# Recommendation model: embedding bag sums, two MLPs, pairwise dots, sigmoid

A Trainium2 kernel in raw Bass, and a series of changes to it. Each change is traced through the code, then its result is given.

The first block gathers embedding rows by indirect DMA, sums them per bag into `sums`, and runs the bottom MLP and the dense share of top layer 0 into `dense_out` and `dense_part`. The second block works through 16 groups of 256 samples, two tiles each: the gpsimd queue gathers bag sums into zeroed `bags`, the tensor engine transposes them (T), forms pairwise dots (Z), transposes the pairs (R) and runs the top MLP (M and P). The tensor, scalar and vector engines walk the same list `order` through `rounds`, in which `LEAD` makes T, Z and R steps run one or two groups ahead of the MLP. PSUM buffers `p_t` and `p_m` have two banks each, and counting semaphores such as `s_tfree`, `s_rlo`, `s_sum` and `s_mfree` release a bank to its next writer.

## The inputs

The reference program's inputs, by name, type and shape:

~~~text
r_lS_o: int32 [26, 4096]
r_lS_i: int32 [26, 4096]
L0_rec_dense_x: float32 [4096, 13]
L0_rec_emb_w: float32 [26, 6250, 128]
L0_rec_bot_w0: float32 [512, 13]
L0_rec_bot_b0: float32 [512]
L0_rec_bot_w1: float32 [256, 512]
L0_rec_bot_b1: float32 [256]
L0_rec_bot_w2: float32 [128, 256]
L0_rec_bot_b2: float32 [128]
L0_rec_top_w0: float32 [1024, 479]
L0_rec_top_b0: float32 [1024]
L0_rec_top_w1: float32 [1024, 1024]
L0_rec_top_b1: float32 [1024]
L0_rec_top_w2: float32 [512, 1024]
L0_rec_top_b2: float32 [512]
L0_rec_top_w3: float32 [256, 512]
L0_rec_top_b3: float32 [256]
L0_rec_top_w4: float32 [1, 256]
L0_rec_top_b4: float32 [1]
~~~

## The kernel

This version passes the check below. Parts that the changes do not touch are left out, as marked.

~~~python
import concourse.bass as bass
from concourse import mybir
from contextlib import ExitStack
import numpy as np
P = 128
TABLES = 26
BATCH = 4096
ROWS = 6250
D = 128
J = BATCH // P
TILES = BATCH // P
NF = TABLES + 1
SHIFTS = NF // 2
PAIRS = NF * SHIFTS
NONE = 1 << 20
TREE = BATCH.bit_length() - 1
DENSE = 13
BOT = [512, 256, 128]
TOP = [1024, 1024, 512, 256]
HALF = 12, 14
MB = 256
STEPS = BATCH // MB
ND = 15
NB = 256
GROUPS = BATCH // NB
CHUNK = 1024
CHUNKS = STEPS
PAIR_CHUNK = 13
SHORT = PAIRS - 2 * P
JQ = 8
QUARTERS = 4
class Chain:
    def __init__(self, engine, sem):
        self.engine, self.sem, self.base, self.n = engine, sem, 0, 0
    def round(self, r, per_round, before):
        self.base, self.n = r * per_round + before, 0
    def did(self, ins):
        self.n += 1
        ins.then_inc(self.sem, 1)
    def settle(self):
        self.engine.wait_ge(self.sem, self.base + self.n)
    def step(self, ins):
        self.did(ins)
        self.settle()
def view(t, offset, dims, partitions=P, start=0):
    whole = t[:]
    width = whole.ap[0][0]
    return bass.AP(whole.tensor, whole.offset + start * width + offset,
                   [[width, partitions]] + [list(d) for d in dims])
def rec_kernel(nc, offsets, indices, dense_t, emb, bw0, bw1, bw2, bbias, tw0x, tws, tw4, tbias, tb4, out):
# ... lines 51 to 54 left out
    ALU = mybir.AluOpType
    ACT = mybir.ActivationFunctionType
    AX = mybir.AxisListType
    sums = nc.dram_tensor("sums", [TABLES * BATCH, D], f32).ap()
    last_row = nc.dram_tensor("last_row", [TILES, P, TABLES], i32).ap()
    dense_out = nc.dram_tensor("dense_out", [P, BATCH], f32).ap()
    dense_part = nc.dram_tensor("dense_part", [STEPS, P, 8, MB], f32).ap()
    sums_v = sums.rearrange("(t p j) d -> t p (j d)", p=P, j=J)
    ctx = ExitStack()
    with ctx:
        def sb(name, shape, dt, c=ctx):
            return c.enter_context(nc.sbuf_tensor(name, shape, dt))
        def pb(name, shape, dt, c=ctx):
            return c.enter_context(nc.psum_tensor(name, shape, dt))
        def sem(name):
            return ctx.enter_context(nc.semaphore(name))
# ... lines 71 to 87 left out
        with ExitStack() as one:
# ... lines 89 to 140 left out
            def _(sp):
                idx_v = indices.rearrange("t (p j) -> p t j", j=J)
                for n, tables in enumerate((slice(0, 2), slice(2, TABLES))):
                    sp.dma_start(idx_raw[:, tables, :], idx_v[:, tables, :]).then_inc(s_idx[n], 16)
                sp.dma_start(off_i[:], offsets).then_inc(s_off, 16)
                sp.dma_start(bw0_sb[:], bw0).then_inc(s_bw, 16)
                sp.dma_start(bw1_sb[:], bw1.rearrange("(k p) o -> p k o", p=P)).then_inc(s_bw, 16)
                sp.dma_start(bw2_sb[:], bw2.rearrange("(k p) o -> p k o", p=P)).then_inc(s_bw, 16)
                sp.dma_start(bbias_sb[:], bbias).then_inc(s_bw, 16)
                sp.dma_start(bias_sb[:], tbias).then_inc(s_w0, 16)
                sp.dma_start(w4_sb[:], tw4).then_inc(s_w0, 16)
                sp.dma_start(b4_sb[:], tb4).then_inc(s_w0, 16)
                sp.dma_start(w0x_sb[:], tw0x).then_inc(s_w0, 16)
                sp.wait_ge(s_last, 1)
                sp.dma_start(last_row.rearrange("i p t -> p i t"), last_i[:]).then_inc(s_lasto, 16)
                sp.wait_ge(s_starts_i, 2)
                sp.wait_ge(s_lasto, 16)
                def stores(r, u):
                    for c in range(QUARTERS):
                        sp.wait_ge(s_summed[u], r * QUARTERS + c + 1)
                        sp.dma_start(sums_v[bass.ds(r * 2 + u, 1), :, bass.ts(c, JQ * D)].rearrange("a p n -> p (a n)"),
                                     rows[u][:, bass.ts(c, JQ), :].rearrange("p j d -> p (j d)")).then_inc(s_stored[u][c], 16)
                def pair(r, mlp):
                    for u in range(2):
                        if mlp:
                            step = r * 2 + u
                            if not isinstance(step, int) or step > 0:
                                sp.wait_ge(s_wlo, step)
                            sp.dma_start(w_raw[:], tws[bass.ds(step * P, P), :]).then_inc(s_wraw, 16)
                            if not isinstance(step, int) or step > 0:
                                sp.wait_ge(s_mm, step * ND)
                            sp.dma_start(xd[:], dense_t[:, bass.ds(step * MB, MB)]).then_inc(s_xd, 16)
                        stores(r, u)
                pair(0, True)
                with sp.Fori(1, STEPS // 2) as r:
                    pair(r, True)
                with sp.Fori(STEPS // 2, TABLES // 2) as r:
                    pair(r, False)
                sp.wait_ge(s_xo, 16 * STEPS)
                for u in range(2):
                    sp.wait_ge(s_part[u], 16 * 4 * STEPS)
                sp.wait_ge(s_w0, 64)
                for u in range(2):
                    for c in range(QUARTERS):
                        sp.wait_ge(s_stored[u][c], 16 * (TABLES // 2))
            @block.gpsimd
            def _(pool):
                pool.iota(table_base[:], pattern=[[ROWS, TABLES], [0, J]], base=0, channel_multiplier=0,
                          allow_small_or_imprecise_dtypes=True).then_inc(s_pool, 1)
                pool.iota(last_base[:], pattern=[[BATCH, TABLES]], base=-1, channel_multiplier=0,
                          allow_small_or_imprecise_dtypes=True).then_inc(s_pool, 1)
                pool.iota(column[:], pattern=[[1, P]], base=0, channel_multiplier=0,
                          allow_small_or_imprecise_dtypes=True).then_inc(s_pool, 1)
                pool.memset(ident[:], 0.0).then_inc(s_ident, 1)
                pool.memset(before[:], 1.0).then_inc(s_ident, 1)
                pool.memset(upto[:], 1.0).then_inc(s_ident, 1)
                pool.wait_ge(s_ident, 3)
                pool.affine_select(out=ident[:], in_=ident[:], compare_op=ALU.not_equal, fill=1.0,
                                   base=0, pattern=[[-1, P]], channel_multiplier=1).then_inc(s_masks, 1)
                pool.affine_select(out=before[:], in_=before[:], compare_op=ALU.is_gt, fill=0.0,
                                   base=0, pattern=[[1, P]], channel_multiplier=-1).then_inc(s_masks, 1)
                pool.affine_select(out=upto[:], in_=upto[:], compare_op=ALU.is_ge, fill=0.0,
                                   base=0, pattern=[[1, P]], channel_multiplier=-1).then_inc(s_masks, 1)
                def gather(r, u):
                    pool.wait_ge(s_idxnow[u], r + 1)
                    for j in range(J):
                        if j % JQ == 0 and not isinstance(r, int):
                            pool.wait_ge(s_stored[u][j // JQ], r * 16)
                            pool.sem_inc(s_filling, 1)
                        pool.indirect_dma_start(
                            out=rows[u][:, j, :], out_offset=None, in_=emb,
                            in_offset=bass.IndirectOffsetOnAxis(ap=idx_now[u][:, j:j + 1], axis=0)).then_inc(s_rows[u][j // JQ], 16)
                gather(0, 0)
                gather(0, 1)
                with pool.Fori(1, TABLES // 2) as r:
                    gather(r, 0)
                    gather(r, 1)
            @block.scalar
            def _(act):
                def dense_step(t):
                    if not isinstance(t, int) or t > 0:
                        act.wait_ge(s_xo, t * 16)
                    for n in range(7):
                        dst = hb0[:, n, :] if n < 4 else hb1[:, n - 4, :] if n < 6 else xo[:]
                        act.wait_ge(s_mm, t * ND + n + 1)
                        nc.scalar.activation(dst, p_mlp[:, n % 2, 0:MB], ACT.Relu,
                                             bias=bbias_sb[:, n:n + 1]).then_inc(s_ev, 1)
                    act.wait_ge(s_ev, t * ND + 7)
                    act.dma_start(dense_out[:, bass.ds(t * MB, MB)], xo[:]).then_inc(s_xo, 16)
                    for o in range(8):
                        n, u = 7 + o, o % 2
                        act.wait_ge(s_mm, t * ND + n + 1)
                        if o >= 2 or not isinstance(t, int) or t > 0:
                            act.wait_ge(s_part[u], (t * 4 + o // 2) * 16)
                        nc.scalar.activation(part[u][:], p_mlp[:, n % 2, 0:MB], ACT.Identity,
                                             bias=bias_sb[:, o:o + 1]).then_inc(s_ev, 1)
                        act.wait_ge(s_ev, t * ND + n + 1)
                        act.dma_start(dense_part[bass.ds(t, 1), :, o, :].rearrange("a p n -> p (a n)"), part[u][:]
                                      ).then_inc(s_part[u], 16)
                def split_hi(t):
                    act.wait_ge(s_wraw, t * 16 + 16)
                    nc.scalar.activation(w_hi[:, bass.ds(t, 1), :].rearrange("p a n -> p (a n)"), w_raw[:],
                                         ACT.Copy).then_inc(s_whi, 1)
                act.wait_ge(s_bw, 64)
                act.wait_ge(s_w0, 64)
                split_hi(0)
                dense_step(0)
                with act.Fori(1, STEPS) as t:
                    split_hi(t)
                    dense_step(t)
            @block.vector
            def _(dve):
                chain = Chain(dve, s_chain)
                dve.wait_ge(s_pool, 3)
                for n, tables in enumerate((slice(0, 2), slice(2, TABLES))):
                    dve.wait_ge(s_idx[n], 16)
                    raw, work = idx_raw[:, tables, :], idx_work[:, tables, :]
# ... lines 258 to 268 left out
                def every(t, start, step):
                    return t[:, start:BATCH:step]
# ... lines 271 to 288 left out
                chain.step(nc.vector.scalar_tensor_tensor(end_s[:], end_s[:], float(-NONE), holds[:], ALU.add, ALU.mult))
                chain.step(nc.vector.tensor_scalar(start_i[:], first_s[:], float(NONE), None, ALU.add))
                nc.vector.scalar_tensor_tensor(last_i[:].rearrange("p i t -> p t i"), end_s[:], float(NONE),
                                               last_base[:].unsqueeze(2).to_broadcast([P, TABLES, TILES]),
                                               ALU.add, ALU.add).then_inc(s_last, 1)
                whole_i = idx_work[:].bitcast(i32)
                chain.step(nc.vector.tensor_scalar(whole_i, start_i[:], J.bit_length() - 1, None, ALU.arith_shift_right))
                nc.vector.tensor_copy(start_hi[:], whole_i).then_inc(s_starts_i, 1)
                chain.step(nc.vector.tensor_scalar(start_i[:], start_i[:], J - 1, None, ALU.bitwise_and))
                nc.vector.tensor_copy(start_lo[:], start_i[:]).then_inc(s_starts_i, 1)
                dve.wait_ge(s_starts_i, 2)
# ... lines 300 to 318 left out
                def table(r, u):
                    t = r * 2 + u
                    last_round = isinstance(r, int) and r == TABLES // 2 - 1
                    for j in range(1, J):
                        if j == 1 or j % JQ == 0:
                            dve.wait_ge(s_rows[u][j // JQ], (r + 1) * (16 * JQ))
                        if j == J - JQ and not last_round:
                            nc.vector.tensor_copy(idx_now[u][:],
                                                  idx_raw[:, bass.ds(t + 2, 1), :].rearrange("p a j -> p (a j)")
# ... lines 328 to 334 left out
                    for j in range(J):
                        ins = nc.vector.scalar_tensor_tensor(rows[u][:, j, :], p_carry[:], begun[:, j:j + 1],
                                                             rows[u][:, j, :], ALU.mult, ALU.add)
                        if j % JQ == JQ - 1:
                            ins.then_inc(s_summed[u], 1)
                    if not (last_round and u == 1):
                        hot(t + 1)
                        dve.wait_ge(s_summed[u], (r + 1) * QUARTERS)
                        runs(t + 1)
                def split_lo(t):
                    dve.wait_ge(s_whi, t + 1)
                    nc.vector.tensor_tensor(w_lo[:, bass.ds(t, 1), :].rearrange("p a n -> p (a n)"), w_raw[:],
                                            w_hi[:, bass.ds(t, 1), :].rearrange("p a n -> p (a n)").bitcast(f32),
                                            ALU.subtract).then_inc(s_wlo, 1)
# ... lines 349 to 352 left out
                for start, stop in ((0, STEPS // 2), (STEPS // 2, TABLES // 2 - 1)):
                    with dve.Fori(start, stop) as r:
                        chain.round(r, per_round, chained)
                        for u in range(2):
# ... lines 357 to 364 left out
            def _(pe):
                pe.wait_ge(s_tree, 1)
                pe.wait_ge(s_masks, 3)
                for n in range(4):
                    if n >= 2:
                        pe.wait_ge(s_trc, n - 1)
                    src = first if n % 2 == 0 else end
                    for m in range(16):
                        i = 16 * (n // 2) + m
# ... lines 374 to 376 left out
                def runs(t):
                    pe.wait_ge(s_hot, (t + 1) * 2)
                    for i in range(TILES):
                        ins = nc.tensor.matmul(p_start[:], hot_p[:, i, :], hot_j[:, i, :],
                                               start=(i == 0), stop=(i == TILES - 1))
                    ins.then_inc(s_hist, 1)
                    pe.wait_ge(s_starts, t + 1)
                    nc.tensor.matmul(p_runs[:, 0:P], starts_b[:], before[:], start=True, stop=True)
                    nc.tensor.matmul(p_runs[:, P:P + 1], upto[:], starts_b[:, 0:1], start=True, stop=True
                                     ).then_inc(s_runs, 1)
                def carry(t, u):
                    pe.wait_ge(s_link, t + 1)
                    pe.wait_ge(s_scan, t + 1)
                    nc.tensor.matmul(p_carry[:], link_m[:], rows[u][:, J - 1, :], start=True, stop=True
                                     ).then_inc(s_carry, 1)
                def dense_step(t, tiles):
                    if tiles[0] == 0:
                        pe.wait_ge(s_xd, t * 16 + 16)
                    for n in tiles:
                        bank = p_mlp[:, n % 2, 0:MB]
                        at = {0: 0, 1: 0, 4: 4, 5: 4, 6: 6, 7: 7}.get(n, n - 1)
                        if not isinstance(t, int) or t * ND + at > 0:
                            pe.wait_ge(s_ev, t * ND + at)
                        if n < 4:
                            ins = nc.tensor.matmul(bank, bw0_sb[:, bass.ts(n, P)], xd[:], start=True, stop=True)
                        elif n < 6:
                            for k in range(4):
                                ins = nc.tensor.matmul(bank, bw1_sb[:, k, bass.ts(n - 4, P)], hb0[:, k, :],
                                                       start=(k == 0), stop=(k == 3))
                        elif n < 7:
                            for k in range(2):
                                ins = nc.tensor.matmul(bank, bw2_sb[:, k, :], hb1[:, k, :],
                                                       start=(k == 0), stop=(k == 1))
                        else:
                            ins = nc.tensor.matmul(bank, w0x_sb[:, bass.ts(n - 7, P)], xo[:], start=True, stop=True)
                        ins.then_inc(s_mm, 1)
                def pair(r, mlp, last=False):
                    for u in range(2):
                        carry(r * 2 + u, u)
                        if mlp:
                            dense_step(r * 2 + u, range(7))
                        if not (last and u):
                            runs(r * 2 + u + 1)
                        if mlp:
                            dense_step(r * 2 + u, range(7, ND))
                runs(0)
                pe.wait_ge(s_bw, 64)
                pe.wait_ge(s_w0, 64)
                pair(0, True)
                with pe.Fori(1, STEPS // 2) as r:
                    pair(r, True)
                with pe.Fori(STEPS // 2, TABLES // 2 - 1) as r:
                    pair(r, False)
                pair(TABLES // 2 - 1, False, last=True)
        with ExitStack() as two:
            bags = [sb(f"bags{b}", [P, HALF[b], D], f32, two) for b in range(2)]
            feat_t = sb("feat_t", [P, P, 32], f32, two)
            dots = sb("dots", [P, NF, 32], f32, two)
            dots_t = sb("dots_t", [P, NF + SHIFTS, 32], f32, two)
            pairs = sb("pairs", [P, PAIRS], f32, two)
            dense_h = sb("dense_h", [P, 8, NB], f32, two)
            top_in = [sb(f"top_in_{part}", [P, 3, NB], f32r, two) for part in ("hi", "lo")]
            act_a = [sb(f"act_a_{part}", [P, 8, NB], f32r, two) for part in ("hi", "lo")]
            act_b = [sb(f"act_b_{part}", [P, 2, NB], f32r, two) for part in ("hi", "lo")]
            act_3 = sb("act_3", [P, 2, NB], f32, two)
            whole = [sb(f"whole{u}", [P, NB], f32, two) for u in range(2)]
            fetch_row = [sb(f"fetch_row{a}", [P, TABLES], i32, two) for a in range(2)]
            dense_in = sb("dense_in", [P, NB], f32, two)
            prob = sb("prob", [1, NB], f32, two)
            p_t = pb("p_t", [P, 2, 4, P], f32, two)
            p_z = pb("p_z", [P, 2, 512], f32, two)
            p_m = pb("p_m", [P, 2, 512], f32, two)
            p_acc = pb("p_acc", [P, 2, 2, NB], f32, two)
            s_row = [sem(f"s_row{a}") for a in range(2)]
            s_fetch2 = sem("s_fetch2")
            s_bags = [sem(f"s_bags{b}") for b in range(2)]
            s_zero = [sem(f"s_zero{b}") for b in range(2)]
            s_dense, s_part_in, s_featx, s_pad = sem("s_dense"), sem("s_part_in"), sem("s_featx"), sem("s_pad")
            s_t, s_tfree = sem("s_t"), sem("s_tfree")
            s_z, s_zact, s_zdve, s_zt, s_dt, s_pairs = (
                sem("s_z"), sem("s_zact"), sem("s_zdve"), sem("s_zt"), sem("s_dt"), sem("s_pairs"))
            s_r, s_rhi, s_rlo = sem("s_r"), sem("s_rhi"), sem("s_rlo")
            s_m, s_sum, s_mfree, s_acc, s_accfree = (
                sem("s_m"), sem("s_sum"), sem("s_mfree"), sem("s_acc"), sem("s_accfree"))
            s_hi, s_lo = sem("s_hi"), sem("s_lo")
            s_out = sem("s_out")
            NT, NZ = (TABLES + 3) // 4, P // 16
            mlp = [("M", 0, (o, 0)) for o in range(8)] + [("M", 1, (0, 0)), ("M", 1, (0, 1))]
            for o in range(1, 8):
                mlp += [("M", 1, (o, 0)), ("M", 1, (o, 1)), ("P", o - 1, None)]
            mlp += [("P", 7, None)] + [("M", 3, (o, k)) for k in range(4) for o in range(2)] + [("M", 4, (0, 0))]
            ahead = {slot: [] for slot in range(len(mlp))}
            LEAD = {}
            for kind, a, slots in (("T", 0, (-9, -9, -1, 0, 3, 5, 6)), ("Z", 0, (8, 9, 10, 11, 12, 13, 14, 15)),
                                   ("T", 1, (16, 17, 18, 19, 20, 21, 22)), ("R", 0, (20,)),
                                   ("Z", 1, (23, 24, 25, 26, 27, 28, 29, 30)), ("R", 1, (39,))):
                for c, slot in enumerate(slots):
                    ahead[slot % len(mlp)].append((kind, a, c))
                    LEAD[kind, a, c] = 2 if slot < 0 else 1
            order = [step for slot, m in enumerate(mlp) for step in ahead[slot] + [m]]
            NM = 19
            BANK_M = [m % 2 for m in range(NM - 1)] + [(NM - 2) % 2]
            LAST_IN_M = [NM - 3, NM - 1] + list(range(NM - 3)) + [NM - 2]
            M_BEFORE = (0, 8, None, 16, 18)
            K_TILES = (3, 8, None, 4, 2)
            PARTS = (1, 2, None, 4, 1)
            ring = [step for step in order if step[0] in "TR"]
            BANK = {step: n % 2 for n, step in enumerate(ring)}
            LAST_IN_BANK = {step: (ring[n - 2], LEAD[step] - LEAD[ring[n - 2]] + (0 if n >= 2 else 1))
                            for n, step in enumerate(ring)}
            NS = 20
            def steps(handlers, g):
                for kind, x, y in order:
                    group = g + LEAD.get((kind, x, y), 0)
                    if not isinstance(g, int) or 0 <= group < GROUPS:
                        handlers[kind](group, x, y)
            def rounds(engine, handlers):
                for g in (-2, -1, 0):
                    steps(handlers, g)
                with engine.Fori(1, GROUPS - 2) as g:
                    steps(handlers, g)
                for g in (GROUPS - 2, GROUPS - 1):
                    steps(handlers, g)
            def wait(engine, semaphore, value):
                if not isinstance(value, int) or value > 0:
                    engine.wait_ge(semaphore, value)
            def tables_of(c):
                return range(4 * c, min(4 * c + 4, TABLES))
            block = two.enter_context(nc.Block())
            @block.sync
            def _(sp):
                def inputs(g):
                    tile = g * 2 if isinstance(g, int) else sp.snap(g * 2)
                    for a in range(2):
                        wait(sp, s_t, (tile + (a - 1)) * NT)
                        sp.dma_start(fetch_row[a][:], last_row[bass.ds(tile + a, 1), :, :].rearrange("a p t -> p (a t)")
                                     ).then_inc(s_row[a], 16)
                        if a == 0:
                            wait(sp, s_featx, g * 2)
                            sp.dma_start(dense_in[:], dense_out[:, bass.ds(g * NB, NB)]).then_inc(s_dense, 16)
                def dense_parts(g):
                    wait(sp, s_sum, g * 8)
                    sp.dma_start(dense_h[:].rearrange("p o n -> p (o n)"),
                                 dense_part[bass.ds(g, 1), :, :, :].rearrange("a p o n -> p (a o n)")
                                 ).then_inc(s_part_in, 16)
                inputs(0)
                inputs(1)
                dense_parts(0)
                with sp.Fori(2, GROUPS) as g:
                    dense_parts(g - 1)
                    inputs(g)
                dense_parts(GROUPS - 1)
            @block.gpsimd
            def _(pool):
                def fetch(g, a):
                    pool.wait_ge(s_row[a], (g + 1) * 16)
                    for b in range(2):
                        pool.wait_ge(s_zero[b], g * 2 + (a + 1))
                        if not isinstance(g, int):
                            pool.sem_inc(s_fetch2, 1)
                        for n in range(HALF[b]):
                            t = HALF[0] * b + n
                            pool.indirect_dma_start(
                                out=bags[b][:, n, :], out_offset=None, in_=sums,
                                in_offset=bass.IndirectOffsetOnAxis(ap=fetch_row[a][:, t:t + 1], axis=0),
                                bounds_check=TABLES * BATCH - 1, oob_is_err=False).then_inc(s_bags[b], 16)
                fetch(0, 0)
                fetch(0, 1)
                with pool.Fori(1, GROUPS) as g:
                    fetch(g, 0)
                    fetch(g, 1)
            @block.tensor
            def _(pe):
                def bank_free(g, step):
                    (kind, a, c), back = LAST_IN_BANK[step]
                    while isinstance(g, int) and g - back >= GROUPS:
                        g -= back
                        (kind, a, c), back = LAST_IN_BANK[kind, a, c]
                    if kind == "T":
                        wait(pe, s_tfree, (g - back) * (2 * NT) + (a * NT + c + 1))
                    else:
                        wait(pe, s_rlo, (g - back) * 2 + (a + 1))
                def transposes(g, a, c):
                    i = g * 2 + a
                    if c in (0, 3):
                        pe.wait_ge(s_bags[c // 3], (i + 1) * (16 * HALF[c // 3]))
                    bank_free(g, ("T", a, c))
                    for n, t in enumerate(tables_of(c)):
                        ins = nc.tensor.transpose(p_t[:, BANK["T", a, c], n, :], bags[0 if t < HALF[0] else 1][:, t if t < HALF[0] else t - HALF[0], :], ident[:])
                    ins.then_inc(s_t, 1)
                def dot(g, a, c):
                    if c == 0:
                        pe.wait_ge(s_tfree, g * (2 * NT) + (a + 1) * NT)
                        pe.wait_ge(s_featx, g * 2 + a + 1)
                    wait(pe, s_zact, g * (2 * NZ) + a * NZ + c - 1)
                    wait(pe, s_zdve, g * (2 * NZ) + a * NZ + c - 1)
                    for n in range(4):
                        four = feat_t[:, bass.ts(4 * c + n, 4), :]
                        ins = nc.tensor.matmul(p_z[:, c % 2, bass.ts(n, 4 * NF)],
                                               four.rearrange("p i f -> p (i f)"), four[:, :, 0:NF],
                                               start=True, stop=True)
                    ins.then_inc(s_z, 1)
                def pair_transposes(g, a, _):
                    pe.wait_ge(s_pairs, g * 2 + a + 1)
                    bank_free(g, ("R", a, 0))
                    for n in range(3):
                        width = min(P, PAIRS - n * P)
                        ins = nc.tensor.transpose(p_t[0:width, BANK["R", a, 0], n, :], pairs[:, n * P:n * P + width], ident[:])
                    ins.then_inc(s_r, 1)
                def in_parts(out_ap, w, x, start, stop, shared=False):
                    nc.tensor.matmul(out_ap, w[0], x[0], start=start, stop=False, skip_group_check=shared)
                    nc.tensor.matmul(out_ap, w[0], x[1], start=False, stop=False, skip_group_check=shared)
                    return nc.tensor.matmul(out_ap, w[1], x[0], start=False, stop=stop, skip_group_check=shared)
                def product(g, layer, tile_part):
                    o, part = tile_part
                    m = M_BEFORE[layer] + o
                    bank = p_m[0:1 if layer == 4 else P, BANK_M[m], 0:NB]
                    if part == 0:
                        last = LAST_IN_M[m]
                        at = g - 1 if m < 2 else g
                        if last < 8:
                            wait(pe, s_sum, at * 8 + last + 1)
                        else:
                            wait(pe, s_mfree, at * (NM - 8) + (last - 7))
                    if layer == 0 and o == 0:
                        pe.wait_ge(s_rlo, g * 2 + 2)
                    K = K_TILES[layer]
                    for k in range(part * K // PARTS[layer], (part + 1) * K // PARTS[layer]):
                        if o == 0 and layer == 1:
                            pe.wait_ge(s_lo, g * NS + k + 1)
                        if o == 0 and layer == 3:
                            pe.wait_ge(s_lo, g * NS + 16 + k + 1)
                        if layer == 4 and k == 0:
                            pe.wait_ge(s_mfree, g * (NM - 8) + NM - 9)
                        if layer == 4:
                            ins = nc.tensor.matmul(bank, w4_sb[:, k:k + 1], act_3[:, k, :],
                                                   start=(k == 0), stop=(k == K - 1))
                            continue
                        height = SHORT if layer == 0 and k == 2 else P
                        chunk, at = {0: (PAIR_CHUNK + k, o * P), 1: (k, o * P), 3: (12, k * TOP[3] + o * P)}[layer]
                        x = top_in if layer == 0 else act_a
                        ins = in_parts(bank, [w[0:height, chunk, at:at + P] for w in (w_hi, w_lo)],
                                       [half[0:height, k, :] for half in x], k == 0, k == K - 1)
                    if k == K - 1:
                        ins.then_inc(s_m, 1)
                def layer_2(g, k, _):
                    pe.wait_ge(s_lo, g * NS + 8 + k + 1)
                    if k == 0:
                        wait(pe, s_accfree, g * 4)
                    for o in range(4):
                        at = (k % 2) * TOP[2] + o * P
                        ins = in_parts(p_acc[:, o // 2, o % 2, :], [w[:, 8 + k // 2, at:at + P] for w in (w_hi, w_lo)],
                                       [half[:, k % 2, :] for half in act_b], k == 0 and o % 2 == 0, k == 7, True)
                        if k == 7:
                            ins.then_inc(s_acc, 1)
                pe.wait_ge(s_pad, 1)
                rounds(pe, {"T": transposes, "Z": dot, "R": pair_transposes, "M": product, "P": layer_2})
            def drop_dots(engine_copy, g, a, c, side):
                for i in (2 * side, 2 * side + 1):
                    ins = engine_copy(
                        view(dots, 4 * c, [[1, 4], [32, NF]], 32, 32 * i),
                        view(p_z, 512 * (c % 2) + i * NF, [[4 * NF, 4], [1, NF]], 32, 32 * i))
                return ins
            @block.scalar
            def _(act):
                def features(g, a, c):
                    n = len(tables_of(c))
                    act.wait_ge(s_t, g * (2 * NT) + a * NT + c + 1)
                    if c == 0:
                        wait(act, s_z, g * (2 * NZ) + a * NZ)
                    nc.scalar.activation(
                        view(feat_t, 1 + 4 * c, [[1, n], [32, 4], [P, 32]]),
                        p_t[:, BANK["T", a, c], 0:n, :].rearrange("p n (i s) -> p n i s", i=4),
                        ACT.Copy).then_inc(s_tfree, 1)
                def dots_out(g, a, c):
                    act.wait_ge(s_z, g * (2 * NZ) + a * NZ + c + 1)
                    if c == 0:
                        wait(act, s_zt, g * 2 + a)
                    drop_dots(lambda o, i: nc.scalar.activation(o, i, ACT.Copy), g, a, c, 0).then_inc(s_zact, 1)
                def pairs_hi(g, a, _):
                    act.wait_ge(s_r, g * 2 + a + 1)
                    wait(act, s_m, (g - 1) * NM + 8)
                    bank = BANK["R", a, 0]
                    nc.scalar.activation(top_in[0][:, 0:2, bass.ts(a, P)], p_t[:, bank, 0:2, :], ACT.Copy)
                    nc.scalar.activation(top_in[0][0:SHORT, 2, bass.ts(a, P)], p_t[0:SHORT, bank, 2, :], ACT.Copy
                                         ).then_inc(s_rhi, 1)
                def layer_out(g, layer, tile_part):
                    o, part = tile_part
                    if part < PARTS[layer] - 1:
                        return
                    m = M_BEFORE[layer] + o
                    if layer == 0:
                        act.wait_ge(s_sum, g * 8 + o + 1)
                        nc.scalar.activation(act_a[0][:, o, :], whole[o % 2][:], ACT.Relu).then_inc(s_hi, 1)
                        return
                    act.wait_ge(s_m, g * NM + m + 1)
                    bank = p_m[:, BANK_M[m], 0:NB]
                    if layer == 1:
                        split_out(g, bank, bias_sb[:, 8 + o:9 + o], act_b[0][:, o % 2, :], 8 + o, s_mfree)
                    elif layer == 3:
                        nc.scalar.activation(act_3[:, o, :], bank, ACT.Relu, bias=bias_sb[:, 20 + o:21 + o]
                                             ).then_inc(s_mfree, 1)
                    else:
                        wait(act, s_out, g * 16)
                        nc.scalar.activation(prob[:], bank[0:1, :], ACT.Sigmoid, bias=b4_sb[:]).then_inc(s_mfree, 1)
                        act.wait_ge(s_mfree, (g + 1) * (NM - 8))
                        act.dma_start(out[bass.ds(g * NB, NB), :].rearrange("b a -> a b"), prob[:]).then_inc(s_out, 16)
                def split_out(g, bank, bias, hi, n, free):
                    wait(act, s_lo, g * NS + n - 1)
                    nc.scalar.activation(whole[n % 2][:], bank, ACT.Relu, bias=bias)
                    nc.scalar.activation(hi, bank, ACT.Relu, bias=bias).then_inc(free, 1)
                def layer_2_out(g, k, _):
                    if k < 7:
                        return
                    for o in range(4):
                        act.wait_ge(s_acc, g * 4 + 2 * (o // 2) + 2)
                        split_out(g, p_acc[:, o // 2, o % 2, :], bias_sb[:, 16 + o:17 + o], act_a[0][:, o, :],
                                  16 + o, s_accfree)
                rounds(act, {"T": features, "Z": dots_out, "R": pairs_hi, "M": layer_out, "P": layer_2_out})
                act.wait_ge(s_out, 16 * GROUPS)
            @block.vector
            def _(dve):
                def features(g, a, c):
# ... lines 700 to 706 left out
                    if c in (2, NT - 1):
                        b = 0 if c == 2 else 1
                        dve.wait_ge(s_t, g * (2 * NT) + a * NT + c + 1)
                        nc.vector.memset(bags[b][:], 0.0).then_inc(s_zero[b], 1)
                def dots_out(g, a, c):
                    dve.wait_ge(s_z, g * (2 * NZ) + a * NZ + c + 1)
# ... lines 713 to 727 left out
                def pairs_lo(g, a, _):
                    bank = BANK["R", a, 0]
                    dve.wait_ge(s_rhi, g * 2 + a + 1)
                    nc.vector.tensor_tensor(top_in[1][:, 0:2, bass.ts(a, P)], p_t[:, bank, 0:2, :],
                                            top_in[0][:, 0:2, bass.ts(a, P)].bitcast(f32), ALU.subtract)
                    nc.vector.tensor_tensor(top_in[1][0:SHORT, 2, bass.ts(a, P)], p_t[0:SHORT, bank, 2, :],
                                            top_in[0][0:SHORT, 2, bass.ts(a, P)].bitcast(f32), ALU.subtract
                                            ).then_inc(s_rlo, 1)
                def lower(lo, hi, n):
                    nc.vector.tensor_tensor(lo, whole[n % 2][:], hi.bitcast(f32), ALU.subtract).then_inc(s_lo, 1)
                def layer_0_lower(g, o):
                    dve.wait_ge(s_hi, g * 8 + o + 1)
                    nc.vector.scalar_tensor_tensor(act_a[1][:, o, :], whole[o % 2][:], 0.0,
                                                   act_a[0][:, o, :].bitcast(f32), ALU.max, ALU.subtract
                                                   ).then_inc(s_lo, 1)
                def layer_out(g, layer, tile_part):
                    o, part = tile_part
                    if layer == 0:
                        if o == 0:
                            dve.wait_ge(s_part_in, g * 16 + 16)
                        dve.wait_ge(s_m, g * NM + o + 1)
                        wait(dve, s_lo, g * NS + o - 1)
                        nc.vector.tensor_tensor(whole[o % 2][:], p_m[:, o % 2, 0:NB], dense_h[:, o, :], ALU.add
                                                ).then_inc(s_sum, 1)
                        if o > 0:
                            layer_0_lower(g, o - 1)
                        if o == 7:
                            layer_0_lower(g, o)
                    elif layer == 1 and part == 1:
                        dve.wait_ge(s_mfree, g * (NM - 8) + o + 1)
                        lower(act_b[1][:, o % 2, :], act_b[0][:, o % 2, :], 8 + o)
                def layer_2_out(g, k, _):
                    if k == 7:
                        for o in range(4):
                            dve.wait_ge(s_accfree, g * 4 + o + 1)
                            lower(act_a[1][:, o, :], act_a[0][:, o, :], 16 + o)
                nc.vector.memset(feat_t[:, :, NF:32], 0.0).then_inc(s_pad, 1)
                for b in range(2):
                    nc.vector.memset(bags[b][:], 0.0).then_inc(s_zero[b], 1)
                rounds(dve, {"T": features, "Z": dots_out, "R": pairs_lo, "M": layer_out, "P": layer_2_out})
def kernel(r_lS_o, r_lS_i, L0_rec_dense_x, L0_rec_emb_w,
           L0_rec_bot_w0, L0_rec_bot_b0, L0_rec_bot_w1, L0_rec_bot_b1, L0_rec_bot_w2, L0_rec_bot_b2,
           L0_rec_top_w0, L0_rec_top_b0, L0_rec_top_w1, L0_rec_top_b1, L0_rec_top_w2, L0_rec_top_b2,
           L0_rec_top_w3, L0_rec_top_b3, L0_rec_top_w4, L0_rec_top_b4):
    import concourse.bacc as bacc
    from concourse.bass_utils import run_bass_kernel_spmd
    def cols(*biases):
        return np.concatenate([np.reshape(b, (-1, P)).T for b in biases], axis=1)
    order = []
    for k in range(1, SHIFTS + 1):
        for n in range(NF):
            hi, lo = max(n, (n + k) % NF), min(n, (n + k) % NF)
            order.append(P + hi * (hi - 1) // 2 + lo)
    w0, w1, w2, w3 = (np.asarray(w) for w in (L0_rec_top_w0, L0_rec_top_w1, L0_rec_top_w2, L0_rec_top_w3))
    chunks = np.concatenate([
        w1.T,
        w2.T.reshape(4, 2, P, TOP[2]).transpose(0, 2, 1, 3).reshape(4 * P, CHUNK),
        w3.T.reshape(4, P, TOP[3]).transpose(1, 0, 2).reshape(P, CHUNK),
        w0.T[order + order[-SHORT:][:P - SHORT]],
    ])
    arrays = {
        "offsets": np.asarray(r_lS_o),
        "indices": np.asarray(r_lS_i),
        "dense_t": np.asarray(L0_rec_dense_x).T,
        "emb": np.reshape(L0_rec_emb_w, (TABLES * ROWS, D)),
        "bw0": np.asarray(L0_rec_bot_w0).T,
        "bw1": np.asarray(L0_rec_bot_w1).T,
        "bw2": np.asarray(L0_rec_bot_w2).T,
        "bbias": cols(L0_rec_bot_b0, L0_rec_bot_b1, L0_rec_bot_b2),
        "tw0x": w0.T[:P],
        "tws": chunks,
        "tw4": cols(L0_rec_top_w4),
        "tbias": cols(L0_rec_top_b0, L0_rec_top_b1, L0_rec_top_b2, L0_rec_top_b3),
        "tb4": np.reshape(L0_rec_top_b4, (1, 1)),
    }
    arrays = {name: np.ascontiguousarray(a) for name, a in arrays.items()}
    nc = bacc.Bacc("TRN2", target_bir_lowering=False, num_devices=1)
    args = [nc.dram_tensor(name, a.shape, mybir.dt.from_np(a.dtype), kind="ExternalInput").ap()
            for name, a in arrays.items()]
    out = nc.dram_tensor("out", (BATCH, 1), mybir.dt.float32, kind="ExternalOutput").ap()
    rec_kernel(nc, *args, out)
    r = run_bass_kernel_spmd(nc, [arrays], core_ids=[0])
    return r.results[0]["out"]
~~~

## The check

Each version is built for the chip and then run in the instruction-level simulator with its race detector on. The run must end, and the outputs must be finite and agree with the reference within bounds. A version can fail by a data race (a PSUM bank conflict among them), a semaphore race, a deadlock, NaN or inf, wrong values, a read of memory that it has not written, or a refusal by the build. The simulator fills memory that was never written with NaN and refuses most reads of bytes that still belong to an earlier tile.

## Change 1, to the kernel above

~~~diff
--- before.py
+++ after.py
@@ -590,9 +590,9 @@
                 def product(g, layer, tile_part):
                     o, part = tile_part
                     m = M_BEFORE[layer] + o
-                    bank = p_m[0:1 if layer == 4 else P, BANK_M[m], 0:NB]
+                    bank = p_m[0:1 if layer == 4 else P, m % 2, 0:NB]
                     if part == 0:
-                        last = LAST_IN_M[m]
+                        last = {0: NM - 1, 1: NM - 2}.get(m, m - 2)
                         at = g - 1 if m < 2 else g
                         if last < 8:
                             wait(pe, s_sum, at * 8 + last + 1)
~~~

The change makes the tensor engine's `product` pick its `p_m` bank as `m % 2` and take its previous tile from an inline rule instead of `BANK_M` and `LAST_IN_M`. Two things are to be checked: whether the `s_mfree` and `s_sum` waits in `product` cover the last reader of each `p_m` bank, and whether the scalar engine's `layer_out` reads every tile from the bank `product` wrote.

`product` now writes tile `m` to bank `m % 2`: the even tiles 0 to 18 share bank 0 and the odd tiles 1 to 17 share bank 1. The inline rule gives tile 0 the last tile 18, tile 1 the last tile 17 and every other tile `m - 2`. With `NM = 19`, tile 0 of group g waits for `s_mfree` at (g - 1) * 11 + 11 and tile 1 at (g - 1) * 11 + 10. Tiles 2 to 9 wait on `s_sum` for tiles 0 to 7. Under the writer's numbering each wait covers the last reader.

The scalar engine's `layer_out` still takes `bank = p_m[:, BANK_M[m], 0:NB]`. `BANK_M` equals `m % 2` for tiles 0 to 17, but its appended entry for tile 18 is `(NM - 2) % 2`, which is 1. Tile 18 is layer 4: `product` writes its row to bank 0, and the sigmoid reads row 0 of bank 1. That bank holds tile 17, a layer 3 sum without bias or Relu. Every value of `prob` is the sigmoid of the wrong number.

Verdict: it gives wrong values.

Result: the version gave wrong values.

~~~text
output 0 (4096, 1): relative error 1.017e+00 (under 2e-2 is asked for); farthest at (4, 0): 1.0 for 0.0
~~~

## Change 2, to the kernel above

~~~diff
--- before.py
+++ after.py
@@ -540,7 +540,6 @@
                                 out=bags[b][:, n, :], out_offset=None, in_=sums,
                                 in_offset=bass.IndirectOffsetOnAxis(ap=fetch_row[a][:, t:t + 1], axis=0),
                                 bounds_check=TABLES * BATCH - 1, oob_is_err=False).then_inc(s_bags[b], 16)
-                fetch(0, 0)
                 fetch(0, 1)
                 with pool.Fori(1, GROUPS) as g:
                     fetch(g, 0)
@@ -762,8 +761,6 @@
                             dve.wait_ge(s_accfree, g * 4 + o + 1)
                             lower(act_a[1][:, o, :], act_a[0][:, o, :], 16 + o)
                 nc.vector.memset(feat_t[:, :, NF:32], 0.0).then_inc(s_pad, 1)
-                for b in range(2):
-                    nc.vector.memset(bags[b][:], 0.0).then_inc(s_zero[b], 1)
                 rounds(dve, {"T": features, "Z": dots_out, "R": pairs_lo, "M": layer_out, "P": layer_2_out})
 def kernel(r_lS_o, r_lS_i, L0_rec_dense_x, L0_rec_emb_w,
            L0_rec_bot_w0, L0_rec_bot_b0, L0_rec_bot_w1, L0_rec_bot_b1, L0_rec_bot_w2, L0_rec_bot_b2,
~~~

The change removes the first gather call, `fetch(0, 0)`, and the two opening memsets of `bags` that increment `s_zero`. Two things are to be checked: whether `s_zero[b]` can reach the value that the first remaining `fetch` waits for, and whether `s_bags[b]` reaches the count that `transposes` awaits for each tile, with that tile's rows in zeroed `bags`.

`fetch(0, 1)` is now the first call on the gpsimd queue, and its `pool.wait_ge(s_zero[b], g * 2 + (a + 1))` asks for 2 at b = 0. With the opening memsets gone, only the memset in the vector engine's `features` adds to `s_zero[b]`. It stands behind `dve.wait_ge(s_t, g * (2 * NT) + a * NT + c + 1)`, and its first instance (g = 0, a = 0, c = 2) needs `s_t` at 3.

`s_t` rises only in `transposes`, whose first step waits for `s_bags[0]` at 1 * 16 * 12 = 192. `s_bags[0]` rises only by the gathers inside `fetch`. So gpsimd waits for the vector memset, that memset for the tensor engine, and the tensor engine for gpsimd, with all three semaphores at 0.

A second fault lies behind this one. The 31 calls left supply 31 * 192 where the last tile awaits 32 * 192, and the first gather would place the rows of `fetch_row[1]` in `bags` that were never zeroed. It is not met, because gpsimd stops before its first gather.

Verdict: it deadlocks.

Result: the version deadlocked.

~~~text
DeadlockException: Deadlock detected!
simulate(): machine quiescent with 64 timeline(s) still parked — deadlock:
  core 0 I-2726: parked on SemWait { wait: SyncWait { sync_type: semaphore, id: 163, ant_name: Some("s_t"), wait_mode: sem_ge_imm, wait_value: Some(7), wait_reg: None }, receive_overhead_ns: 0 }
  core 0 I-2784: parked on SemWait { wait: SyncWait { sync_type: semaphore, id: 157, ant_name: Some("s_zero0"), wait_mode: sem_ge_imm, wait_value: Some(2), wait_reg: None }, receive_overhead_ns: 8 }
  core 0 I-3049: parked on DeviceAcquire { device: Engine { engine: PE, component: WAIT_STAGE }, role: OTHER, parts: DeviceParts { mask: 65535, mode: 0 } }
[cut]
~~~

## Change 3, to the kernel above

~~~diff
--- before.py
+++ after.py
@@ -464,22 +464,20 @@
             mlp = [("M", 0, (o, 0)) for o in range(8)] + [("M", 1, (0, 0)), ("M", 1, (0, 1))]
             for o in range(1, 8):
                 mlp += [("M", 1, (o, 0)), ("M", 1, (o, 1)), ("P", o - 1, None)]
-            mlp += [("P", 7, None)] + [("M", 3, (o, k)) for k in range(4) for o in range(2)] + [("M", 4, (0, 0))]
+            mlp += [("P", 7, None), ("M", 3, (0, 0)), ("M", 3, (1, 0)), ("M", 4, (0, 0))]
             ahead = {slot: [] for slot in range(len(mlp))}
             LEAD = {}
-            for kind, a, slots in (("T", 0, (-9, -9, -1, 0, 3, 5, 6)), ("Z", 0, (8, 9, 10, 11, 12, 13, 14, 15)),
-                                   ("T", 1, (16, 17, 18, 19, 20, 21, 22)), ("R", 0, (20,)),
-                                   ("Z", 1, (23, 24, 25, 26, 27, 28, 29, 30)), ("R", 1, (39,))):
+            for kind, a, slots in (("T", 0, (-3, -3, -1, 3, 4, 5, 6)), ("Z", 0, (7, 8, 9, 10, 10, 11, 12, 13)),
+                                   ("T", 1, (14, 15, 16, 17, 18, 19, 20)), ("R", 0, (17,)),
+                                   ("Z", 1, (21, 22, 23, 25, 26, 27, 29, 30)), ("R", 1, (34,))):
                 for c, slot in enumerate(slots):
                     ahead[slot % len(mlp)].append((kind, a, c))
                     LEAD[kind, a, c] = 2 if slot < 0 else 1
             order = [step for slot, m in enumerate(mlp) for step in ahead[slot] + [m]]
             NM = 19
-            BANK_M = [m % 2 for m in range(NM - 1)] + [(NM - 2) % 2]
-            LAST_IN_M = [NM - 3, NM - 1] + list(range(NM - 3)) + [NM - 2]
             M_BEFORE = (0, 8, None, 16, 18)
             K_TILES = (3, 8, None, 4, 2)
-            PARTS = (1, 2, None, 4, 1)
+            PARTS = (1, 2, None, 1, 1)
             ring = [step for step in order if step[0] in "TR"]
             BANK = {step: n % 2 for n, step in enumerate(ring)}
             LAST_IN_BANK = {step: (ring[n - 2], LEAD[step] - LEAD[ring[n - 2]] + (0 if n >= 2 else 1))
@@ -549,9 +547,6 @@
             def _(pe):
                 def bank_free(g, step):
                     (kind, a, c), back = LAST_IN_BANK[step]
-                    while isinstance(g, int) and g - back >= GROUPS:
-                        g -= back
-                        (kind, a, c), back = LAST_IN_BANK[kind, a, c]
                     if kind == "T":
                         wait(pe, s_tfree, (g - back) * (2 * NT) + (a * NT + c + 1))
                     else:
@@ -590,9 +585,9 @@
                 def product(g, layer, tile_part):
                     o, part = tile_part
                     m = M_BEFORE[layer] + o
-                    bank = p_m[0:1 if layer == 4 else P, BANK_M[m], 0:NB]
+                    bank = p_m[0:1 if layer == 4 else P, m % 2, 0:NB]
                     if part == 0:
-                        last = LAST_IN_M[m]
+                        last = {0: NM - 1, 1: NM - 2}.get(m, m - 2)
                         at = g - 1 if m < 2 else g
                         if last < 8:
                             wait(pe, s_sum, at * 8 + last + 1)
@@ -670,7 +665,7 @@
                         nc.scalar.activation(act_a[0][:, o, :], whole[o % 2][:], ACT.Relu).then_inc(s_hi, 1)
                         return
                     act.wait_ge(s_m, g * NM + m + 1)
-                    bank = p_m[:, BANK_M[m], 0:NB]
+                    bank = p_m[:, m % 2, 0:NB]
                     if layer == 1:
                         split_out(g, bank, bias_sb[:, 8 + o:9 + o], act_b[0][:, o % 2, :], 8 + o, s_mfree)
                     elif layer == 3:
~~~

The change runs each layer 3 tile in one part, moves the look-ahead slots, picks `p_m` banks by `m % 2`, and drops the `while` loop from `bank_free`. Two things are to be checked: whether `product` and `layer_out` agree on each `p_m` bank and its last reader, and whether every `bank_free` wait names a step that runs, including in the last rounds.

`product` and `layer_out` both use `m % 2`, so tiles 16, 17 and 18 lie in banks 0, 1 and 0 for writer and reader alike. The inline rule gives tile 0 the last tile 18 and tile 1 the last tile 17, and `s_mfree` rises 11 times a group in tile order. With `PARTS[3]` at 1, each layer 3 tile runs its four k in one step. This place holds.

`mlp` has 35 entries, so slots -3 and -1 become 32 and 34. The `ring` has 16 steps and ends with T(0,0), T(0,1), T(0,2), R(1). `LAST_IN_BANK` of R(1) is T(0,1) with `back` = 1 - 2 = -1, which means T(0,1) of group g + 1. For group 15 the wait is 16 * 14 + 2 = 226. In round 14 `steps` skips that T(0,1), because 14 + 2 is not below `GROUPS` = 16.

The scalar `features` raises `s_tfree` 14 times in each of 16 groups, 224 in all. The tensor engine stops before the last R(1); `pairs_hi` then waits for `s_r` and `pairs_lo` for `s_rhi`, and neither raises `s_tfree`.

Verdict: it deadlocks.

Result: the version deadlocked.

~~~text
DeadlockException: Deadlock detected!
simulate(): machine quiescent with 13 timeline(s) still parked — deadlock:
  The program has branches, so an instruction said to be still to come may never run.
  Core 0: PE is stuck at I-5305 (Matmult, kernel.py:579): s_tfree (Sem164) is 224 and must be >= 226. Everything found on this core that adds to it has run; ACT I-6406 (Activation, kernel.py:642) is the last in program order.
  Core 0: DVE is stuck at I-7235 (TensorTensor, kernel.py:726): s_rhi (Sem172) is 31 and must be >= 32. ACT I-6471 (Activation, kernel.py:656) would add 1, but comes 2 instructions after I-6469, where ACT is stuck.
[cut]
~~~

## Change 4, to the kernel above

~~~diff
--- before.py
+++ after.py
@@ -464,39 +464,42 @@
             mlp = [("M", 0, (o, 0)) for o in range(8)] + [("M", 1, (0, 0)), ("M", 1, (0, 1))]
             for o in range(1, 8):
                 mlp += [("M", 1, (o, 0)), ("M", 1, (o, 1)), ("P", o - 1, None)]
-            mlp += [("P", 7, None)] + [("M", 3, (o, k)) for k in range(4) for o in range(2)] + [("M", 4, (0, 0))]
+            mlp += [("P", 7, None), ("M", 3, (0, 0)), ("M", 3, (1, 0)), ("M", 4, (0, 0))]
             ahead = {slot: [] for slot in range(len(mlp))}
             LEAD = {}
-            for kind, a, slots in (("T", 0, (-9, -9, -1, 0, 3, 5, 6)), ("Z", 0, (8, 9, 10, 11, 12, 13, 14, 15)),
+            for kind, a, slots in (("T", 0, (-3, -2, -1, 1, 3, 4, 6)), ("Z", 0, (8, 9, 10, 11, 12, 13, 14, 15)),
                                    ("T", 1, (16, 17, 18, 19, 20, 21, 22)), ("R", 0, (20,)),
-                                   ("Z", 1, (23, 24, 25, 26, 27, 28, 29, 30)), ("R", 1, (39,))):
+                                   ("Z", 1, (23, 24, 25, 26, 27, 28, 29, 30)), ("R", 1, (34,))):
                 for c, slot in enumerate(slots):
                     ahead[slot % len(mlp)].append((kind, a, c))
                     LEAD[kind, a, c] = 2 if slot < 0 else 1
             order = [step for slot, m in enumerate(mlp) for step in ahead[slot] + [m]]
             NM = 19
-            BANK_M = [m % 2 for m in range(NM - 1)] + [(NM - 2) % 2]
-            LAST_IN_M = [NM - 3, NM - 1] + list(range(NM - 3)) + [NM - 2]
             M_BEFORE = (0, 8, None, 16, 18)
             K_TILES = (3, 8, None, 4, 2)
-            PARTS = (1, 2, None, 4, 1)
+            PARTS = (1, 2, None, 1, 1)
             ring = [step for step in order if step[0] in "TR"]
             BANK = {step: n % 2 for n, step in enumerate(ring)}
-            LAST_IN_BANK = {step: (ring[n - 2], LEAD[step] - LEAD[ring[n - 2]] + (0 if n >= 2 else 1))
-                            for n, step in enumerate(ring)}
+            LAST_IN_BANK = {step: (ring[n - 2], 0 if n >= 2 else 1) for n, step in enumerate(ring)}
             NS = 20
-            def steps(handlers, g):
+            def steps(kind_inter, kind_mlp, handlers, g):
                 for kind, x, y in order:
-                    group = g + LEAD.get((kind, x, y), 0)
-                    if not isinstance(g, int) or 0 <= group < GROUPS:
-                        handlers[kind](group, x, y)
-            def rounds(engine, handlers):
-                for g in (-2, -1, 0):
-                    steps(handlers, g)
-                with engine.Fori(1, GROUPS - 2) as g:
-                    steps(handlers, g)
-                for g in (GROUPS - 2, GROUPS - 1):
-                    steps(handlers, g)
+                    if kind in "MP" and kind_mlp:
+                        handlers[kind](g, x, y)
+                    if kind in "TZR" and kind_inter:
+                        handlers[kind](g + 1, x, y)
+            def rounds(engine, handlers, round_start=None):
+                for g in (-1, 0):
+                    if round_start:
+                        round_start(g, True)
+                    steps(True, g >= 0, handlers, g)
+                with engine.Fori(1, GROUPS - 1) as g:
+                    if round_start:
+                        round_start(g, True)
+                    steps(True, True, handlers, g)
+                if round_start:
+                    round_start(GROUPS - 1, False)
+                steps(False, True, handlers, GROUPS - 1)
             def wait(engine, semaphore, value):
                 if not isinstance(value, int) or value > 0:
                     engine.wait_ge(semaphore, value)
@@ -590,9 +593,9 @@
                 def product(g, layer, tile_part):
                     o, part = tile_part
                     m = M_BEFORE[layer] + o
-                    bank = p_m[0:1 if layer == 4 else P, BANK_M[m], 0:NB]
+                    bank = p_m[0:1 if layer == 4 else P, m % 2, 0:NB]
                     if part == 0:
-                        last = LAST_IN_M[m]
+                        last = {0: NM - 1, 1: NM - 2}.get(m, m - 2)
                         at = g - 1 if m < 2 else g
                         if last < 8:
                             wait(pe, s_sum, at * 8 + last + 1)
@@ -670,7 +673,7 @@
                         nc.scalar.activation(act_a[0][:, o, :], whole[o % 2][:], ACT.Relu).then_inc(s_hi, 1)
                         return
                     act.wait_ge(s_m, g * NM + m + 1)
-                    bank = p_m[:, BANK_M[m], 0:NB]
+                    bank = p_m[:, m % 2, 0:NB]
                     if layer == 1:
                         split_out(g, bank, bias_sb[:, 8 + o:9 + o], act_b[0][:, o % 2, :], 8 + o, s_mfree)
                     elif layer == 3:
~~~

The change runs each layer 3 tile in one part, moves the look-ahead slots, picks `p_m` banks by `m % 2`, and gives every T, Z and R step group `g + 1`. Two things are to be checked: whether all T steps of a tile precede in `order` the `dot` steps awaiting their `s_tfree` count, and whether `LAST_IN_BANK` names each `p_t` bank's previous user.

`mlp` has 35 entries, so slots -3, -2 and -1 of T(0,c) become 32, 33 and 34, while T(0,3) to T(0,6) stand at 1, 3, 4 and 6. `steps` now gives all of them group `g + 1`. Within a round, T(0,0) to T(0,2) of a tile thus follow the tile's first `dot`, at slot 8, which awaits `s_tfree` at 7 for group 0 with only four T steps before it. This place is broken, but an earlier slot stops first.

`LAST_IN_BANK` takes `ring[n - 2]`, one group back for n = 0 and 1, which is each bank's previous user. The counts, however, assume T steps in the order c = 0 to 6. In round -1, T(0,3) and T(0,4) find wait values of -11 and 0, run, and bring `s_t` to 2. T(0,5), at slot 4, follows T(0,3) in its bank and awaits `s_tfree` at 0 * 7 + 3 + 1 = 4.

The scalar engine's first step is `features` for T(0,3), which awaits `s_t` at 4. The tensor engine holds `s_t` at 2, the scalar engine holds `s_tfree` at 0, and neither moves.

Verdict: it deadlocks.

Result: the version deadlocked.

~~~text
DeadlockException: Deadlock detected!
simulate(): machine quiescent with 41 timeline(s) still parked — deadlock:
  core 0 I-2726: parked on SemWait { wait: SyncWait { sync_type: semaphore, id: 163, ant_name: Some("s_t"), wait_mode: sem_ge_imm, wait_value: Some(7), wait_reg: None }, receive_overhead_ns: 0 }
  core 0 I-2865: parked on SemWait { wait: SyncWait { sync_type: semaphore, id: 157, ant_name: Some("s_zero0"), wait_mode: sem_ge_imm, wait_value: Some(2), wait_reg: None }, receive_overhead_ns: 8 }
  core 0 I-3139: parked on DeviceAcquire { device: Engine { engine: PE, component: WAIT_STAGE }, role: OTHER, parts: DeviceParts { mask: 65535, mode: 0 } }
[cut]
~~~

## Change 5, to the kernel above

~~~diff
--- before.py
+++ after.py
@@ -464,22 +464,20 @@
             mlp = [("M", 0, (o, 0)) for o in range(8)] + [("M", 1, (0, 0)), ("M", 1, (0, 1))]
             for o in range(1, 8):
                 mlp += [("M", 1, (o, 0)), ("M", 1, (o, 1)), ("P", o - 1, None)]
-            mlp += [("P", 7, None)] + [("M", 3, (o, k)) for k in range(4) for o in range(2)] + [("M", 4, (0, 0))]
+            mlp += [("P", 7, None), ("M", 3, (0, 0)), ("M", 3, (1, 0)), ("M", 4, (0, 0))]
             ahead = {slot: [] for slot in range(len(mlp))}
             LEAD = {}
-            for kind, a, slots in (("T", 0, (-9, -9, -1, 0, 3, 5, 6)), ("Z", 0, (8, 9, 10, 11, 12, 13, 14, 15)),
-                                   ("T", 1, (16, 17, 18, 19, 20, 21, 22)), ("R", 0, (20,)),
-                                   ("Z", 1, (23, 24, 25, 26, 27, 28, 29, 30)), ("R", 1, (39,))):
+            for kind, a, slots in (("T", 0, (-3, -3, -1, 3, 4, 5, 6)), ("Z", 0, (7, 8, 9, 10, 10, 11, 12, 13)),
+                                   ("T", 1, (14, 15, 16, 17, 18, 19, 20)), ("R", 0, (17,)),
+                                   ("Z", 1, (21, 22, 23, 25, 26, 27, 29, 30)), ("R", 1, (34,))):
                 for c, slot in enumerate(slots):
                     ahead[slot % len(mlp)].append((kind, a, c))
                     LEAD[kind, a, c] = 2 if slot < 0 else 1
             order = [step for slot, m in enumerate(mlp) for step in ahead[slot] + [m]]
             NM = 19
-            BANK_M = [m % 2 for m in range(NM - 1)] + [(NM - 2) % 2]
-            LAST_IN_M = [NM - 3, NM - 1] + list(range(NM - 3)) + [NM - 2]
             M_BEFORE = (0, 8, None, 16, 18)
             K_TILES = (3, 8, None, 4, 2)
-            PARTS = (1, 2, None, 4, 1)
+            PARTS = (1, 2, None, 1, 1)
             ring = [step for step in order if step[0] in "TR"]
             BANK = {step: n % 2 for n, step in enumerate(ring)}
             LAST_IN_BANK = {step: (ring[n - 2], LEAD[step] - LEAD[ring[n - 2]] + (0 if n >= 2 else 1))
@@ -590,9 +588,9 @@
                 def product(g, layer, tile_part):
                     o, part = tile_part
                     m = M_BEFORE[layer] + o
-                    bank = p_m[0:1 if layer == 4 else P, BANK_M[m], 0:NB]
+                    bank = p_m[0:1 if layer == 4 else P, m % 2, 0:NB]
                     if part == 0:
-                        last = LAST_IN_M[m]
+                        last = {0: NM - 1, 1: NM - 2}.get(m, m - 2)
                         at = g - 1 if m < 2 else g
                         if last < 8:
                             wait(pe, s_sum, at * 8 + last + 1)
@@ -670,7 +668,7 @@
                         nc.scalar.activation(act_a[0][:, o, :], whole[o % 2][:], ACT.Relu).then_inc(s_hi, 1)
                         return
                     act.wait_ge(s_m, g * NM + m + 1)
-                    bank = p_m[:, BANK_M[m], 0:NB]
+                    bank = p_m[:, m % 2, 0:NB]
                     if layer == 1:
                         split_out(g, bank, bias_sb[:, 8 + o:9 + o], act_b[0][:, o % 2, :], 8 + o, s_mfree)
                     elif layer == 3:
~~~

The change runs each layer 3 tile in one part, moves the look-ahead slots of the T, Z and R steps, and picks `p_m` banks by `m % 2`. Two things are to be checked: whether `bank_free` awaits the last executed user of each `p_t` bank in the first and last rounds, and whether `product` and `layer_out` agree on each `p_m` bank and its last reader.

With 35 entries in `mlp`, the `ring` runs T(0,3) to T(0,6), T(1,0) to T(1,3), R(0), T(1,4) to T(1,6), T(0,0) to T(0,2), R(1). In round -2, T(0,0) and T(0,1) of group 0 compute -1 and 0, for banks not yet used. In round -1, T(0,4) computes 0 for an R(1) that was skipped. T(0,3), just before it on the tensor engine, has awaited `s_tfree` at 3, which counts the read of T(0,1), the bank's real last user. In round 14, R(1) of group 15 names T(0,1) of group 16; the `while` loop steps on to T(1,6) of group 15, value 15 * 14 + 14 = 224, which `features` reaches. The moved slots keep T(0,6) and T(1,6), at 6 and 20, before their tile's first `dot`, at 7 and 21, and R(0) and R(1), at 17 and 34, behind their tile's last `dot`, at 13 and 30.

`product` and `layer_out` both index `m % 2`. Tile 18 follows tile 16 in bank 0 (`s_mfree` at g * 11 + 9). The next group's tile 0 awaits 11, the sigmoid's increment, and tile 1 awaits 10, tile 17's. Tiles 2 to 9 await `s_sum` from the vector engine's adds, and tiles 10 to 17 await `s_mfree` for `m - 2`. Every bank is read before it is rewritten.

Verdict: it passes the check.

Result: the version passed the check.
